# A change to a kernel

A Trainium2 kernel in raw Bass. Each change is traced through the code before it is run; then its result is given, and at the end why.

## The inputs

The reference program's inputs, by name, type and shape:

~~~text
L0_attn_x: float32 [4, 1024, 512]
L0_attn_Wq: float32 [512, 512]
L0_attn_Wk: float32 [512, 512]
L0_attn_Wv: float32 [512, 512]
L0_attn_Wo: float32 [512, 512]
L0_attn_rms_w: float32 [512]
L0_ffn_W_syn: float32 [2048, 512]
L0_ffn_b_syn: float32 [2048]
L0_ffn_W_out: float32 [512, 2048]
L0_ffn_b_out: float32 [512]
L0_ffn_gamma: float32 [512]
L0_ffn_beta: float32 [512]
~~~

## The kernel

This version passes the check below. Parts that the changes do not touch are left out, as marked.

~~~python
from contextlib import ExitStack
import concourse.bass as bass
from concourse import mybir
F32 = mybir.dt.float32
F16 = mybir.dt.float16
BF16 = mybir.dt.bfloat16
I32 = mybir.dt.int32
ALU = mybir.AluOpType
ACT = mybir.ActivationFunctionType
AX = mybir.AxisListType
P = 128
E = 512
H, DH = 16, 32
HG = H // 4
N = 2048
KB = E // P
NB = N // P
TOPK = max(1, int(N * (1.0 - 0.9)))
NT = 32
CHUNKS = 8
RING = 5
XS = 256.0
WS = 2.0 ** 14
AS = 256.0
QS = 32.0
# ... lines 26 to 34 left out
def build(nc, x, Wq, Wk, Wv, Wo, rms_w, W_syn, b_syn, W_out, b_out, gamma, beta,
          t_rot, t_dmask, t_qdec, t_kdec, t_rc, t_keep, t_ident, t_iota, out):
    ctx = ExitStack()
    with ctx:
        def sb(name, shape, dt):
            return ctx.enter_context(nc.sbuf_tensor(name, shape, dt))[:]
# ... lines 41 to 46 left out
        woutT = sb("woutT", [P, NB, E], F16)
        wo = sb("wo", [P, 2, KB, E], F16)
        rot = sb("rot", [P, CHUNKS, 3, 8], F32)
        dmask = sb("dmask", [P, H, P], F32)
        qdec = sb("qdec", [P, HG, P], F32)
        kdec = sb("kdec", [P, H], F32)
        rc = sb("rc", [P, CHUNKS, HG], F32)
        keep = sb("keep", [P, CHUNKS], F32)
        ident = sb("ident", [P, P], F32)
        ident16 = sb("ident16", [P, P], F16)
# ... lines 57 to 63 stand in the diff
        gam = sb("gam", [P, E], F32)
        bet = sb("bet", [P, E], F32)
# ... lines 66 to 69 left out
        hT = area1[:, 3 * N:4 * N].bitcast(F16).rearrange("p (b t) -> p b t", t=P)
        area2 = sb("area2", [P, 3 * KB * E], F32)
# ... lines 72 to 77 stand in the diff
        unused = Pr.rearrange("p r j c -> p (r j c)").bitcast(F16)
        pair_c = sb("pair_c", [P, 2 * E], F32)
# ... lines 80 to 83 left out
        xr, xn = xrn[:, :, 0, :], xrn[:, :, 1, :]
# ... lines 85 to 87 left out
        aT = pair_a[:, 0:E].rearrange("p (g c) -> p g c", g=HG)
        sq = pair_a[:, E:2 * E].rearrange("p (g c) -> p g c", g=HG)
        weighed = [Pr[:, 0], Pr[:, 1], aT, sq]
        state = sb("state", [P, P], F32)
# ... lines 92 to 98 stand in the diff
        st6 = sb("st6", [P, 2, 6], F32)
        seed6 = sb("seed6", [P, 4, 6], F32)
        c = sb("c", [P, 64], F32)
        names = {}
        def col(name, n=1):
            k = names.setdefault(name, sum(m for m in widths.values()))
            widths.setdefault(name, n)
            return c[:, k:k + n]
        widths = {}
        mv, ve, r256, nm = col("mv", 2), col("ve"), col("r256"), col("nm")
        mvD, veD, rD = col("mvD", 2), col("veD"), col("rD")
        mrD = col("mrD")
        veR, rstdR = col("veR"), col("rstdR")
        mhalf, half = col("mhalf"), col("half")
        xsum, xmean, xvar, eps_x = (col(k) for k in ("xsum", "xmean", "xvar", "eps_x"))
        ysum, ymean, yvar, eps_y = (col(k) for k in ("ysum", "ymean", "yvar", "eps_y"))
        none_left, crowded = col("none_left"), col("crowded")
        nt0, nt1, pre, nt2, t2 = (col(k) for k in ("nt0", "nt1", "pre", "nt2", "t2"))
        s1, s2, s3, rank, val, m8, fail, thr = (col(k) for k in ("s1", "s2", "s3", "rank", "val", "m8", "fail", "thr"))
        ndh, noff, vq = col("ndh"), col("noff"), col("vq")
        gs, so, ppp = col("gs"), col("so"), col("ppp")
# ... lines 120 to 126 stand in the diff
        rmsw = sb("rmsw", [P, KB], F32)
        syn_thr, out_thr = (pc[:, 21:22], pc[:, 22:23]), (pc[:, 46:47], pc[:, 47:48])
# ... lines 129 to 131 left out
        woutT32 = woutT.rearrange("p b n -> p (b n)").bitcast(F32)
        syn_in = [woutT32[:, 0:N], woutT32[:, N:2 * N], area1[:, 0:N], area1[:, N:2 * N]]
        out_in = [hl.rearrange("p a n -> p (a n)").bitcast(F32), area1[:, 3 * N:4 * N], syn_in[0], syn_in[1]]
        qkv_in = area2.rearrange("p (m b d) -> p m b d", m=3, b=KB)
# ... lines 136 to 141 left out
        rows4 = ctx.enter_context(nc.psum_tensor("rows4", [P, HG * 512], F32))[:]
        sbank = [rows4[:, i * 512:(i + 1) * 512] for i in range(HG)]
        p_av = sbank[3]
        p_ffn, p_wo = pb("p_ffn"), pb("p_wo")
# ... lines 146 to 149 left out
        half_ffn = [p_ffn[:, 0:E // 2], p_av[:, 0:E // 2]]
        h_flips = [proj[0], proj[1], sbank[1], sbank[2]]
        rowsums = {"syn": p_wo[:, 8:12], "out": p_wo[:, 16:20]}
        S = {k: sem(k) for k in (
            *(f"{w}_loaded{q}" for w in ("syn", "out") for q in range(4)), *(f"qkv_loaded{m}" for m in range(3)),
            "synT0", "synT2", "syn_flip", "syn_flat1", "syn_flat3", "x_flip", *(f"outT{q}" for q in range(4)),
            "ident_loaded", "ident16_ready", "rot_loaded", "b_loaded", "bb_loaded", "rows_loaded", "tables_loaded", "dmask_loaded", "wo_loaded", "constants",
            "qkv_abs", "row_ready", "row_top", "row_all", "qkv_scale", "qkv_whi0", "qkv_whi1", "qkv_whi2", "qkv_wlo",
            "bsyn_max", "bout_ready", "syn_abs", "syn_absv", "syn_sum", "syn_thr", "syn_sign", "syn_tern",
            "out_abs", "out_sum", "out_mean", "out_thr", "out_sign", *(f"out_tern{q}" for q in range(4)), "gb_scale", "gb_ready", "wo_scaled", "wo_abs", "wo_factor", "wo_high", "wo_low", "spread", "spread_root",
# ... lines 160 to 166 stand in the diff
            "ffn_done", "y_ready", "yst", "rD_ready", "yn_ready", "yg_ready", "out_ready", "out_stored", "seed", "passed")}
        block = ctx.enter_context(nc.Block())
# ... lines 169 to 173 left out
        def wait(eng, name, tile, per, n):
            value = tile.n * per + n
            if value <= 0:
                return
            eng.wait_ge(S[name], value)
        def apart(eng):
            eng.sem_inc(S["passed"], 1)
        def slot(ring, t):
            return ring[:, t.n % RING, :]
# ... lines 183 to 191 left out
        T28, T29, T30, T31 = Tile(NT // 2 - 2, 0), Tile(NT // 2 - 2, 1), Tile(NT // 2 - 1, 0), Tile(NT // 2 - 1, 1)
# ... lines 193 to 316 left out
        def _(act):
# ... lines 318 to 336 left out
            def qkv_high(m):
                act.wait_ge(S["qkv_scale"], m + 1)
                nc.scalar.activation(wqkv[:, 0, :, m * E:(m + 1) * E], qkv_in[:, m], ACT.Copy,
                                     scale=pc[:, 36 + m:37 + m]).then_inc(S[f"qkv_whi{m}"], 1)
# ... lines 341 to 362 left out
            def out_mean():
# ... lines 364 to 366 left out
            def qkv_out(b, m):
# ... lines 368 to 372 left out
                nc.scalar.activation(dst, proj[(b.par + m) % 2], ACT.Copy,
                                     scale=QS / (WS * XS)).then_inc(S["qkv_out"], 1)
# ... lines 375 to 383 left out
            def row_shift(a):
                wait(act, "r256_ready", a, 1, 1)
                nc.scalar.activation(nm, xmean, ACT.Copy, scale=r256).then_inc(S["nm_ready"], 1)
            def out_stats(d):
                wait(act, "y_ready", d, 1, 1)
                nc.scalar.activation(ymean, ysum, ACT.Copy, scale=-1.0 / E).then_inc(S["yst"], 1)
                wait(act, "yst", d, 4, 1)
                nc.scalar.activation(dump_y, net(d), ACT.Square, bias=ymean, accum_out=yvar).then_inc(S["yst"], 1)
                wait(act, "yst", d, 4, 2)
                nc.scalar.activation(veD, yvar, ACT.Identity, scale=1.0 / E, bias=eps_y).then_inc(S["yst"], 1)
            def out_shift(d):
                wait(act, "rD_ready", d, 1, 1)
                nc.scalar.activation(mrD, ymean, ACT.Copy, scale=rD).then_inc(S["yst"], 1)
            def state_scaled(t):
# ... lines 398 to 401 left out
                for g in range(HG):
                    head = slice(g * DH, (g + 1) * DH)
                    nc.scalar.activation(kvs[:, head], state[:, head], ACT.Copy,
                                         scale=rc[:, t.n % CHUNKS, g:g + 1]).then_inc(S["kvs_ready"], 1)
# ... lines 406 to 408 left out
            def guess_moved(t):
                wait(act, "sum1", t, 1, 1)
                wait(act, "nt_step", t, 5, 1)
                nc.scalar.activation(nt1, s1, ACT.Identity, scale=ndh, bias=pre).then_inc(S["nt_step"], 1)
            def guess_settled(t):
# ... lines 414 to 417 left out
                nc.scalar.activation(nt2, s2, ACT.Identity, scale=ndh, bias=pre).then_inc(S["nt_step"], 1)
                wait(act, "nt_step", t, 5, 4)
                nc.scalar.activation(t2, nt2, ACT.Copy, scale=-1.0).then_inc(S["nt_step"], 1)
            def normalised(a):
                wait(act, "nm_ready", a, 1, 1)
                wait(act, "y_ready", a, 1, -RING + 1)
# ... lines 424 to 432 left out
            def qk_high(b):
                for m in range(2):
                    wait(act, "rot_step", b, 4, 4)
                    wait(act, "kST" if m else "qST", b, 16, 0)
                    nc.scalar.activation(qks[:, m, 0], qk[:, b.par, m * E:(m + 1) * E], ACT.Copy).then_inc(S["qk_hi"], 1)
            def syn_flat(q):
                for g in range(4):
                    act.wait_ge(S["syn_flip"], 2 * q - 2 + g + 1)
                    nc.scalar.activation(wsynT[:, 4 * q + g].rearrange("p k t -> p (k t)"), flips[q][g],
                                         ACT.Copy).then_inc(S["syn_flat3"], 1)
            def prologue():
                first, second = Tile(0, 0), Tile(0, 1)
                act.dma_start(ident, t_ident).then_inc(S["ident_loaded"], 16)
# ... lines 446 to 471 left out
                syn_flat(3)
# ... lines 473 to 481 stand in the diff
                wait(act, "av_done", t, 1, 0)
# ... lines 483 to 486 left out
            def third_count(t):
                wait(act, "nt_step", t, 5, 5)
                if t.n == NT - 1:
# ... lines 490 to 494 left out
            def hidden_high(u, src):
                wait(act, "h_ready", u, 1, 1)
# ... lines 497 to 499 left out
                nc.scalar.activation(hl[:, 0, :], src, ACT.Copy).then_inc(S["hi_ready"], 1)
            def out_normalised(d):
                wait(act, "yst", d, 4, 4)
                nc.scalar.activation(net(d), net(d), ACT.Identity, scale=rD, bias=mrD).then_inc(S["yn_ready"], 1)
            def attention_out(t):
                wait(act, "av_done", t, 1, 1)
                wait(act, "al_ready", t, 1, 0)
                nc.scalar.activation(aT, heads_out, ACT.Copy).then_inc(S["aT_ready"], 1)
                wait(act, "ss_done", t, 1, 0)
                nc.scalar.activation(sq, heads_out, ACT.Square).then_inc(S["sq_ready"], 1)
# ... lines 510 to 532 left out
            def second_step():
# ... lines 534 to 548 left out
                sign("out", out_in[1], signs_b, out_thr[1])
                act.wait_ge(S["outT0"], 16)
# ... lines 551 to 556 stand in the diff
                if t.n == 0:
                    first_step()
# ... lines 559 to 576 left out
                qkv_out(b, 2)
                state_scaled(t)
# ... lines 579 to 590 stand in the diff
                wait(act, "ffn_done", T31, 1, 0)
                nc.scalar.activation(hT[:, 4 * q:4 * q + 4, :].rearrange("p b t -> p (b t)"), h_flips[q],
                                     ACT.Copy).then_inc(S["hq_high"], 1)
            def last_steps():
# ... lines 595 to 597 left out
                diagonal(T30)
                second_count(T31)
                guess_settled(T31)
                attention_high(T30)
# ... lines 602 to 608 stand in the diff
                last_high(0)
                last_high(1)
                out_normalised(T29)
                out_stats(T30)
                last_high(2)
                last_high(3)
                out_shift(T30)
                out_normalised(T30)
# ... lines 617 to 620 left out
        def _(pool):
            nc.gpsimd.memset(mhalf, -0.5).then_inc(S["constants"], 1)
            nc.gpsimd.memset(half, 0.5).then_inc(S["constants"], 1)
            nc.gpsimd.memset(ones, 1.0).then_inc(S["constants"], 1)
            nc.gpsimd.memset(ones16, 1.0).then_inc(S["constants"], 1)
# ... lines 626 to 631 left out
            def low_half(a):
                wait(pool, "xn_ready", a, 1, 1)
                wait(pool, "xh_ready", a, 1, 1)
                nc.gpsimd.tensor_tensor(xhl[:, 1, :], slot(xn, a), xhl[:, 0, :], ALU.subtract).then_inc(S["xl_ready"], 1)
# ... lines 636 to 642 stand in the diff
                q4 = qk[:, b.par, :].rearrange("p (h a e) -> p h a e", a=2, e=16)
                r4 = rt.rearrange("p (h a e) -> p h a e", a=2, e=8)
                cos = trig[:, 0, :].unsqueeze(1).unsqueeze(1).to_broadcast([P, 2 * H, 2, 8])
                for a_ in range(2):
                    sn = trig[:, 1 + a_, :].unsqueeze(1).to_broadcast([P, 2 * H, 8])
# ... lines 648 to 651 left out
            def rotary_added(b):
# ... lines 653 to 655 left out
                nc.gpsimd.tensor_tensor(q4[:, :, :, 0:8], q4[:, :, :, 0:8], r4, ALU.add).then_inc(S["rot_step"], 1)
# ... lines 657 to 663 left out
            def q_joined(t):
                wait(pool, "qST", t, 16, 16)
                wait(pool, "inter_done", t, 1, -1)
                nc.gpsimd.tensor_tensor(qTd, qkT[:, 0, 0], qkT[:, 0, 1], ALU.add).then_inc(S["qT_joined"], 1)
            def prologue():
# ... lines 669 to 686 left out
                pool.wait_ge(S["spread"], 1)
                nc.gpsimd.tensor_tensor(pc[:, 55:56], pc[:, 52:53], half, ALU.pow).then_inc(S["spread_root"], 1)
            def root_of_squares(u):
                wait(pool, "veR_ready", u, 1, 1)
                nc.gpsimd.tensor_tensor(rstdR, veR, mhalf, ALU.pow).then_inc(S["rstdR_ready"], 1)
# ... lines 692 to 695 left out
            def attention_low(u):
                wait(pool, "ah_ready", u, 1, 1)
                wait(pool, "w_out", u, 1, 2 if u.n < NT - 1 else 1)
                nc.gpsimd.tensor_tensor(ahl[:, 1], aT, ahl[:, 0], ALU.subtract).then_inc(S["al_ready"], 1)
# ... lines 700 to 705 left out
            def squares_added(t):
                wait(pool, "sq_ready", t, 1, 1)
                nc.gpsimd.tensor_tensor(sq[:, 0:2, :], sq[:, 0:2, :], sq[:, 2:4, :], ALU.add).then_inc(S["sq_sum"], 1)
                wait(pool, "sq_sum", t, 2, 1)
                nc.gpsimd.tensor_tensor(sq[:, 0, :], sq[:, 0, :], sq[:, 1, :], ALU.add).then_inc(S["sq_sum"], 1)
# ... lines 711 to 713 left out
            def out_added(d):
                wait(pool, "yg_ready", d, 1, 1)
                wait(pool, "att_added", d, 1, 1)
                if d.n < NT - 3:
                    wait(pool, "out_stored", d, 16, 0)
                nc.gpsimd.tensor_tensor(final(d), net(d), slot(xr, d), ALU.add).then_inc(S["out_ready"], 1)
            def out_threshold():
                pool.wait_ge(S["out_mean"], 1)
                nc.gpsimd.tensor_scalar(out_thr[0], scale_out, 1e-8, 0.5, ALU.add, ALU.mult).then_inc(S["out_thr"], 1)
                pool.wait_ge(S["out_thr"], 1)
                nc.gpsimd.tensor_scalar(out_thr[1], out_thr[0], -1.0, 1.0, ALU.mult, ALU.mult).then_inc(S["out_thr"], 1)
            def step(pool, i, p):
# ... lines 726 to 731 left out
                wait(pool, "kv_done", t, 1, 0)
                if t.n == 0:
                    pool.wait_ge(S["tables_loaded"], 5 * 16)
                nc.gpsimd.tensor_tensor(vd.rearrange("p (h e) -> p h e", h=H),
# ... lines 736 to 744 stand in the diff
                    power(r256, ve, "r256_ready")
                if t.n == 0:
                    out_threshold()
# ... lines 748 to 755 stand in the diff
                    wait(pool, "ln_stat", a, 4, 4)
# ... lines 757 to 763 stand in the diff
                    squares_added(t)
# ... lines 765 to 768 left out
                if t.n == 0:
                    rotary(b)
                    rotary_added(b)
                    pool.wait_ge(S["bb_loaded"], 3 * 16)
                    nc.gpsimd.tensor_scalar(boutx, boutx, XS, 1.0, ALU.mult, ALU.mult).then_inc(S["bout_ready"], 1)
                    pool.wait_ge(S["bout_ready"], 1)
# ... lines 775 to 783 left out
            def last_steps():
                wait(pool, "h_ready", T30, 1, 1)
# ... lines 786 to 805 left out
        def _(pe):
            after = {(1, 0): ("qkv_out", 2), (1, 1): ("qkv_out", 3), (0, 3): ("qkv_out", 6), (0, 4): ("qkv_out", 5),
                     (1, 3): ("z_out", 4), (1, 4): ("z_out", 3)}
            def row_flipped(k):
# ... lines 810 to 815 left out
                nc.tensor.transpose(p_ffn[0:1, at:at + P], pc[:, c0:c0 + 1], ident).then_inc(S["row_ready"], 1)
            def row_spread(k):
                pe.wait_ge(S["row_top"], k + 1)
                spread = p_wo[:, k:k + 1] if k < 4 else p_ffn[:, 0:1]
                nc.tensor.matmul(spread, ones[0:1, :], tops[0:1, k:k + 1], start=True,
                                 stop=True).then_inc(S["row_all"], 1)
            def sums_spread(w):
# ... lines 823 to 828 left out
                nc.tensor.matmul(rowsums[w], ones, pc[:, c0:c0 + 4], start=True, stop=True).then_inc(S[f"{w}_sum"], 1)
            def syn_flipped(q):
                for g in range(4):
                    if q == 3:
                        pe.wait_ge(S["syn_flat1"], g + 1)
                    for k in range(KB):
                        at = slice(g * E + k * P, g * E + (k + 1) * P)
                        for n, signs in enumerate((syn_other[q], syn_t[q])):
                            pe.wait_ge(S["syn_sign"], q - 1 + n + 1)
                            last = nc.tensor.matmul(flips[q][g][:, k * P:(k + 1) * P], signs[:, at], ident16,
                                                    start=n == 0, stop=n == 1)
                    last.then_inc(S["syn_flip"], 1)
            def x_flipped(a):
                for l, name in enumerate(("xh_ready", "xl_ready")):
                    wait(pe, name, a, 1, 1)
                    for k in range(KB):
                        last = nc.tensor.matmul(x_flips[a.n][l][:, k * P:(k + 1) * P], xhl[:, l, k * P:(k + 1) * P],
                                                ident16, start=True, stop=True)
                    last.then_inc(S["x_flip"], 1)
            def projection(b, n, between=None):
# ... lines 849 to 858 left out
                if n < 3:
                    halves = ((0, 0), (1, 0), (0, 1)) if b.n == 0 else ((0, 0), (0, 1), (1, 0))
                    terms = [(k, l, w) for l, w in halves for k in range(KB)] if b.n == 0 else [
# ... lines 862 to 873 left out
                for m, (k, w) in enumerate(pairs):
# ... lines 875 to 878 left out
                    last = nc.tensor.matmul(bank, xT[:, b.par, k, :], w, start=m == 0, stop=m == len(pairs) - 1)
                last.then_inc(S["qkv_done" if n < 3 else "z_done"], 1)
# ... lines 881 to 914 left out
            def head_out(b, i):
                return sbank[i][rows32((i - b) % 4), 0:P]
            def scores(t):
                wait(pe, "qST", t, 16, 16)
                wait(pe, "kST", t, 16, 16)
# ... lines 920 to 925 stand in the diff
                            last = nc.tensor.matmul(sbank[i][:, b * P:(b + 1) * P], qkT[rows32(i), 1, l, b, :],
                                                    qkT[rows32(i), 0, m, b, :], start=l + m == 0, stop=l == 1)
                last.then_inc(S["scores_done"], 1)
            def values(t):
                wait(pe, "P_ready", t, 4, 4)
                for b in range(HG):
                    for i in range(HG):
                        h = 4 * b + i
                        last = nc.tensor.matmul(head_out(b, i), v[:, t.par, h * DH:(h + 1) * DH], weighed[i][:, b, :],
                                                start=t.n == 0, stop=True, skip_group_check=True)
                last.then_inc(S["av_done"], 1)
            def earlier_values(t):
# ... lines 938 to 940 left out
                for b in range(HG):
                    for i in range(HG):
                        last = nc.tensor.matmul(head_out(b, i), state[rows32(i), b * DH:(b + 1) * DH], qTd[rows32(i), b, :],
                                                start=True, stop=False, skip_group_check=True)
                last.then_inc(S["inter_done"], 1)
            def state_added(t):
                wait(pe, "vd_ready", t, 1, 1)
                wait(pe, "sq_ready", t, 1, 1)
                for h in range(H):
                    b, i = h // 4, h % 4
                    last = nc.tensor.matmul(sbank[2][rows32(i), b * DH:(b + 1) * DH],
                                            qk[:, t.par, E + h * DH:E + (h + 1) * DH],
                                            vd[:, h * DH:(h + 1) * DH], start=True, stop=True)
# ... lines 954 to 973 stand in the diff
                for q in (0, 2, 3):
                    pe.wait_ge(S[f"outT{q}"], 16)
                for k in range(2 * NB):
# ... lines 977 to 980 left out
                    if k == NB:
                        wait(pe, "loT", d, 16, 16)
                    for cols in (slice(0, P), slice(2 * P, E)):
                        nc.tensor.matmul(p_ffn[:, cols], hT[:, k, :], woutT[:, k % NB, cols],
                                         start=k == 0 and cols.start == 0, stop=False, skip_group_check=True)
                pe.wait_ge(S["outT1"], 16)
                for k in range(2 * NB):
                    last = nc.tensor.matmul(p_ffn[:, P:2 * P], hT[:, k, :], woutT[:, k % NB, P:2 * P],
                                            start=False, stop=k == 2 * NB - 1, skip_group_check=True)
                last.then_inc(S["ffn_done"], 1)
            def network_low(d, between=None):
                wait(pe, "loT", d, 16, 16)
# ... lines 993 to 1011 stand in the diff
                nc.tensor.matmul(sbank[0][:, 0:1], sq[:, 0, :], ones[:, 0:1], start=True, stop=True).then_inc(S["ss_done"], 1)
# ... lines 1013 to 1043 left out
            def last_failures():
                wait(pe, "fail_ready", T31, 1, 1)
# ... lines 1046 to 1052 stand in the diff
                wait(pe, "z_out", T31, 4, 4)
                wait(pe, "P_ready", T31, 4, 4)
                for k in range(4):
                    last = nc.tensor.transpose(h_flips[q][:, k * P:(k + 1) * P],
                                               z[:, 1, (4 * q + k) * P:(4 * q + k + 1) * P], ident)
                last.then_inc(S["hq_flip"], 1)
            def last_network(q, name):
                pe.wait_ge(S[name], q + 1)
                wait(pe, "y_ready", T31, 1, 0)
# ... lines 1062 to 1068 left out
            def last_halves():
                pe.wait_ge(S["hq_low"], 4)
                for l in range(2):
                    for at in (0, NB):
                        for k in range(NB - 4, NB):
                            last = network_half(at, k, l)
                    last.then_inc(S["ffn_done"], 1)
# ... lines 1076 to 1101 left out
        def _(dve):
            done = [0]
            def then(ins):
                done[0] += 1
                ins.then_inc(S["seed"], 1)
                dve.wait_ge(S["seed"], done[0])
# ... lines 1108 to 1118 left out
            def qkv_factor(m):
                dve.wait_ge(S["row_all"], m + 1)
                bound, pow_, scale = pc[:, 27 + m:28 + m], pc[:, 33 + m:34 + m], pc[:, 36 + m:37 + m]
# ... lines 1122 to 1124 left out
                nc.vector.tensor_scalar(scale, scale, WS, None, ALU.mult).then_inc(S["qkv_scale"], 1)
            def qkv_weights():
# ... lines 1127 to 1141 left out
                then(nc.vector.tensor_scalar(ppp, ppp, QS ** -3, None, ALU.mult))
# ... lines 1143 to 1147 left out
            def wo_factor():
                dve.wait_ge(S["row_all"], 5)
                then(nc.vector.tensor_scalar(pc[:, 59:60], p_ffn[:, 0:1], 1e-30, None, ALU.max))
# ... lines 1151 to 1156 stand in the diff
                dve.wait_ge(S["qkv_scale"], m + 1)
                nc.vector.scalar_tensor_tensor(wqkv[:, 1, :, m * E:(m + 1) * E], qkv_in[:, m], pc[:, 36 + m:37 + m],
                                               wqkv[:, 0, :, m * E:(m + 1) * E], ALU.mult,
                                               ALU.subtract).then_inc(S["qkv_wlo"], 1)
            def biases():
                dve.wait_ge(S["b_loaded"], 16)
                then(nc.vector.tensor_reduce(pc[:, 40:41], bs16, AX.X, ALU.max))
                then(nc.vector.tensor_reduce(pc[:, 42:43], bs16, AX.X, ALU.min))
                then(nc.vector.tensor_scalar(pc[:, 42:43], pc[:, 42:43], -1.0, None, ALU.mult))
                nc.vector.tensor_tensor(pc[:, 40:41], pc[:, 40:41], pc[:, 42:43], ALU.max).then_inc(S["bsyn_max"], 1)
# ... lines 1167 to 1190 left out
            def row_stats(a):
                dve.wait_ge(S[f"x_loaded{a.par}"], a.half * 16 + 16)
                nc.vector.bn_stats(st6[:, 0, :], slot(xr, a)).then_inc(S["ln_stat"], 1)
# ... lines 1194 to 1196 left out
                nc.vector.tensor_scalar(ve, mv[:, 1:2], LN_EPS, 1.0 / (XS * XS), ALU.add, ALU.mult).then_inc(S["ln_stat"], 2)
# ... lines 1198 to 1200 left out
            def z_chunk(b, n):
# ... lines 1202 to 1204 left out
                nc.vector.scalar_tensor_tensor(z[:, b.par, n * 512:(n + 1) * 512], proj[(b.par + 3 + turn(b, n)) % 2], gs,
                                               gb[:, n * 512:(n + 1) * 512], ALU.mult, ALU.add).then_inc(S["z_out"], 1)
# ... lines 1207 to 1209 left out
            def prologue():
# ... lines 1211 to 1213 left out
                nc.vector.tensor_copy(ident16, ident).then_inc(S["ident16_ready"], 1)
# ... lines 1215 to 1233 left out
                nc.vector.tensor_scalar(pc[:, 52:53], pc[:, 51:52], 1e-30, None, ALU.max).then_inc(S["spread"], 1)
# ... lines 1235 to 1238 left out
                nc.vector.scalar_tensor_tensor(nt0, pc[:, 55:56], -1.2816, pc[:, 56:57], ALU.mult,
                                               ALU.add).then_inc(S["guess_ready"], 1)
                wo_factor()
            def wo_high():
                dve.wait_ge(S["wo_factor"], 1)
                nc.vector.tensor_scalar(wo[:, 0], wo_in, pc[:, 58:59], None, ALU.mult).then_inc(S["wo_high"], 1)
            def wo_low():
                dve.wait_ge(S["wo_high"], 1)
                dve.wait_ge(S["wo_factor"], 1)
                nc.vector.scalar_tensor_tensor(wo[:, 1], wo_in, pc[:, 58:59], wo[:, 0], ALU.mult,
                                               ALU.subtract).then_inc(S["wo_low"], 1)
            def ternary_of_signs(q, n):
                dve.wait_ge(S["out_sign"], n)
                if q < 3:
                    nc.vector.tensor_tensor(out_t[q], out_t[q], signs_b, ALU.add).then_inc(S[f"out_tern{q}"], 1)
                else:
                    for l in range(2):
                        part = out_t[q][:, l * N // 2:(l + 1) * N // 2]
                        nc.vector.tensor_tensor(part, part, halves_3[l], ALU.add).then_inc(S["out_tern3"], 1)
            def probs(t, i):
                wait(dve, "scores_done", t, 1, 1)
                if i < 2:
                    wait(dve, *(("sum2", t, 1, 1) if t.n == NT - 1 else ("sum3", t, 1, 1)))
                else:
                    wait(dve, "al_ready", t, 1, 0)
                    wait(dve, "ss_done", t, 1, 0)
                nc.vector.scalar_tensor_tensor(weighed[i], sbank[i].rearrange("p (b c) -> p b c", b=HG), ppp, dmask4[:, i],
# ... lines 1266 to 1288 stand in the diff
                wait(dve, "top_step", t, 12, 0)
                for n in range(4 * k, 4 * k + 4):
                    nc.vector.max(cand[:, 0, 8 * n:8 * n + 8], masked[:, n * SEG:(n + 1) * SEG]).then_inc(S["seg_done"], 1)
            def flags(u, counted):
                wait(dve, "fail_all", u, 1, 1)
                nc.vector.tensor_copy(failint[0:1, 0:1], counted).then_inc(S["fail_count"], 1)
            def state_moved(u):
                wait(dve, "kv_done", u, 1, 1)
                wait(dve, "kvs_ready", u, 4, 4)
                kp = keep[:, u.n % CHUNKS:u.n % CHUNKS + 1]
                nc.vector.scalar_tensor_tensor(state, sbank[2][:, 0:P], kp, kvs, ALU.mult, ALU.add).then_inc(S["state_ready"], 1)
            def mean_square(u):
                wait(dve, "ss_done", u, 1, 1)
                nc.vector.tensor_scalar(veR, sbank[0][:, 0:1], 1.0 / E, LN_EPS, ALU.mult, ALU.add).then_inc(S["veR_ready"], 1)
            def threshold(u):
                wait(dve, "fail_count", u, 1, 1)
# ... lines 1305 to 1324 left out
            def next_guess(u):
                nc.vector.tensor_scalar(vq, val, -0.25, None, ALU.mult).then_inc(S["guess_step"], 1)
                wait(dve, "guess_step", u, 1, 1)
                nc.vector.scalar_tensor_tensor(nt0, nt0, 0.75, vq, ALU.mult, ALU.add).then_inc(S["guess_ready"], 1)
            def hidden(u, dst):
                wait(dve, "thr_ready", u, 1, 1)
                nc.vector.scalar_tensor_tensor(dst, z[:, u.par, :], thr, z[:, u.par, :], ALU.is_ge,
# ... lines 1332 to 1338 stand in the diff
                    dve.wait_ge(S["out_tern1"], 1)
                wait(dve, "yst", d, 4, 0)
                nc.vector.scalar_tensor_tensor(net(d), p_ffn, so, slot(xn, d), ALU.mult, ALU.add,
                                               accum_out=ysum).then_inc(S["y_ready"], 1)
# ... lines 1343 to 1348 left out
            def selection(t, between=None):
                wait(dve, "sum3", t, 1, 1)
                nc.vector.tensor_scalar(rank, s3, -0.5, TOPK - N / 2, ALU.mult, ALU.add).then_inc(S["top_step"], 1)
# ... lines 1352 to 1370 left out
                nc.vector.tensor_scalar(failed, none_left, crowded, None, ALU.max).then_inc(S["fail_ready"], 1)
# ... lines 1372 to 1393 left out
            def following_step():
# ... lines 1395 to 1408 left out
                probs(t, 2)
# ... lines 1410 to 1415 stand in the diff
                attention_added(u)
                selection(t)
                z_chunk(b, 2)
            def step(dve, i, p):
# ... lines 1420 to 1423 left out
                z_chunk(t, 3)
# ... lines 1425 to 1440 stand in the diff
                    return
# ... lines 1442 to 1461 left out
            def last_low(q):
                dve.wait_ge(S["hq_high"], q + 1)
                nc.vector.tensor_tensor(hT[:, NB + 4 * q:NB + 4 * q + 4, :].rearrange("p b t -> p (b t)"), h_flips[q],
                                        hT[:, 4 * q:4 * q + 4, :].rearrange("p b t -> p (b t)"),
                                        ALU.subtract).then_inc(S["hq_low"], 1)
            def last_steps():
# ... lines 1468 to 1475 stand in the diff
                network_out(T29)
                attention_normalised(T30)
# ... lines 1478 to 1485 left out
                attention_added(T30)
# ... lines 1487 to 1493 stand in the diff
                last_hidden(0)
                network_out(T30)
# ... lines 1496 to 1500 left out
                last_low(2)
# ... lines 1502 to 1508 stand in the diff
                    nc.vector.scalar_tensor_tensor(part, half_ffn[l], so, part, ALU.mult, ALU.add).then_inc(S["y_ready"], 1)
                    wait(dve, "y_ready", T31, 1, l + 1)
# ... lines 1511 to 1514 left out
                wait(dve, "rD_ready", T30, 1, 1)
                nc.vector.tensor_scalar(veD, mvD[:, 1:2], LN_EPS * XS * XS, None, ALU.add).then_inc(S["half_stat"], 1)
                nc.vector.scalar_tensor_tensor(last, last, mvD[:, 0:1], gam, ALU.subtract, ALU.mult).then_inc(S["t_ready"], 1)
                dve.wait_ge(S["t_ready"], 1)
                wait(dve, "rD_ready", T31, 1, 1)
                wait(dve, "att_added", T31, 1, 1)
                nc.vector.scalar_tensor_tensor(last, last, rD, slot(xr, T31), ALU.mult, ALU.add).then_inc(S["out_ready"], 1)
# ... lines 1522 to 1570 left out
~~~

## The check

Each version is built for the chip and then run in the instruction-level simulator with its race detector on. The run must end, and the outputs must be finite and agree with the reference within bounds. A version can fail by a data race, a semaphore race, a deadlock, NaN or inf, wrong values, a read of memory that it has not written, or a refusal by the build. The simulator fills memory that was never written with NaN and refuses most reads of bytes that still belong to an earlier tile. The race detector takes semaphore waits and drains, with what follows from them, as order. Queue order serves between TensorE's matmuls and transposes, except in the row-tile case below; on another engine it does not order a compute instruction's write after an earlier compute instruction's read, whatever the distance. It also counts as data races, when nothing orders them, two engines on one PSUM bank and 32-partition quadrant, reads included; two matmuls from different row tiles of one tiling mode into one bank and quadrant; and two Pool instructions in which different Q7 cores both read or both write the same 16 partitions, the cores being counted from each operand's start partition. A wait on an engine's compute instruction covers its earlier compute instructions. Most reads of SBUF or PSUM bytes last written under another tensor's name are refused, padding included.

## Change 1, to the kernel above

~~~diff
--- before.py
+++ after.py
@@ -57,7 +57,7 @@
         iota = sb("iota", [P, RANKS], F32)
         ones = sb("ones", [P, P], F32)
         ones16 = sb("ones16", [P, P], BF16)
-        diag = sb("diag", [P, P], BF16)
+        diag = sb("diag", [P, P], F32)
         ahl = sb("ahl", [P, 2, KB, P], F16)
         gb = sb("gb", [P, N], F32)
         boutx = sb("boutx", [P, E], F32)
@@ -72,6 +72,7 @@
         qks = area2[:, 2048:3072].bitcast(F16).rearrange("p (m l n) -> p m l n", m=2, l=2)
         qkT = area2[:, 3072:4096].bitcast(F16).rearrange("p (m l b c) -> p m l b c", m=2, l=2, b=HG)
         qTd = area2[:, 4096:4608].rearrange("p (g c) -> p g c", g=HG)
+        dump_x, dump_y = (area2[:, 4608 + 256 * n:4864 + 256 * n].bitcast(BF16) for n in range(2))
         qk = area2[:, 0:2048].rearrange("p (r n) -> p r n", r=2)
         v = sb("v", [P, 2, E], F32)
         Pr = sb("Pr", [P, 2, 4, P], F32)
@@ -92,7 +93,6 @@
         kvs = sb("kvs", [P, P], F32)
         pair_b = sb("pair_b", [P, 2 * E], F32)
         y, o = pair_b[:, 0:E], pair_b[:, E:2 * E]
-        dump_x, dump_y = sb("dump_x", [P, E], BF16), sb("dump_y", [P, E], BF16)
         cand = sb("cand", [P, 2, SEGS * 8], F32)
         top = sb("top", [P, RANKS], F32)
         sel = sb("sel", [P, RANKS], F32)
@@ -120,7 +120,7 @@
         scale_syn, scale_out = col("scale_syn"), col("scale_out")
         fb8 = col("fb8", 8)
         tops = col("tops", 5)
-        step_up, mant, att_factor, wo_back = col("step_up"), col("mant"), col("att_factor"), col("wo_back")
+        wo_back, wo_units, out_units = col("wo_back"), col("wo_units"), col("out_units")
         failed = fail.bitcast(BF16)[:, 0:1]
         failint = sb("failint", [P, 1], I32)
         pc = sb("pc", [P, 64], F32)
@@ -160,7 +160,7 @@
             "x_loaded0", "x_loaded1", "ln_stat", "r256_ready", "nm_ready", "xn_ready", "xh_ready", "xl_ready", "xT_ready",
             "qkv_done", "z_done", "qkv_out", "z_out", "rot_step", "vd_ready", "beta_added", "xnb_ready",
             "qT_joined", "qTd_ready", "qk_hi", "qk_lo", "qST", "kST", "scores_done", "P_ready", "inter_done", "av_done",
-            "aT_ready", "factor_step", "diag_ready", "factors_spread", "an_ready", "ah_ready", "al_ready", "sq_ready", "kv_done", "ss_done", "veR_ready", "rstdR_ready", "wo_done", "att_added",
+            "aT_ready", "units_ready", "wo_seeded", "ffn_seeded", "diag_ready", "factors_spread", "an_ready", "ah_ready", "al_ready", "sq_ready", "kv_done", "ss_done", "veR_ready", "rstdR_ready", "wo_done", "att_added",
             "sq_sum", "kvs_ready", "state_ready",
             "guess_step", "guess_ready", "sum1", "sum2", "sum3", "nt_step", "w_out", "seg_done", "top_step",
             "hq_ready", "hq_flip", "hq_high", "hq_low", "half_stat", "t_ready", "fail_ready", "fail_all", "fail_count", "general", "thr_ready", "h_ready", "hi_ready", "lo_ready", "hiT", "loT",
@@ -473,9 +473,21 @@
                 wo_rows()
                 sums("out", (2, 3, 1, 0))
             def diagonal(u):
-                wait(act, "factor_step", u, 3, 1)
+                wait(act, "rstdR_ready", u, 1, 1)
                 wait(act, "factors_spread", u, 1, 0)
-                nc.scalar.activation(diag, ident, ACT.Copy, scale=step_up).then_inc(S["diag_ready"], 1)
+                nc.scalar.activation(diag, ident, ACT.Copy, scale=rstdR).then_inc(S["diag_ready"], 1)
+            def projection_seeded(u):
+                wait(act, "att_added", u, 1, 0)
+                if u.n == 1:
+                    act.wait_ge(S["bb_loaded"], 3 * 16)
+                    act.wait_ge(S["wo_factor"], 1)
+                nc.scalar.activation(p_wo, bet, ACT.Copy, scale=wo_units).then_inc(S["wo_seeded"], 1)
+            def network_seeded(d):
+                wait(act, "y_ready", d, 1, 0)
+                if d.n == 1:
+                    act.wait_ge(S["bout_ready"], 1)
+                    act.wait_ge(S["units_ready"], 1)
+                nc.scalar.activation(p_ffn, boutx, ACT.Copy, scale=out_units).then_inc(S["ffn_seeded"], 1)
             def first_count(t):
                 wait(act, "guess_ready", t, 1, 1)
                 wait(act, "z_out", t, 4, 4)
@@ -551,6 +563,7 @@
                 sign("out", out_in[1], out_t[1], out_thr[0])
                 normalised(a)
                 attention_out(t)
+                projection_seeded(t)
                 qk_high(b)
             def step(act, i, p):
                 a, b, t, u, d = (stage(i, p, k) for k in (2, 1, 0, -1, -2))
@@ -579,12 +592,14 @@
                 if a:
                     row_stats(a)
                 out_stats(d)
+                network_seeded(u)
                 if a:
                     row_shift(a)
                     normalised(a)
                 attention_out(t)
                 out_shift(d)
                 out_normalised(d)
+                projection_seeded(t)
                 qk_high(b)
             def last_high(q):
                 act.wait_ge(S["hq_flip"], q + 1)
@@ -602,7 +617,9 @@
                 hidden_high(T30, z[:, 0, :])
                 third_count(T31)
                 out_stats(T29)
+                network_seeded(T30)
                 attention_out(T31)
+                projection_seeded(T31)
                 out_shift(T29)
                 diagonal(T31)
                 attention_high(T31)
@@ -636,7 +653,8 @@
             def biases(a):
                 wait(pool, "xl_ready", a, 1, 1)
                 nc.gpsimd.tensor_tensor(slot(xn, a), slot(xn, a), boutx, ALU.add).then_inc(S["xnb_ready"], 1)
-                nc.gpsimd.tensor_tensor(slot(xr, a), slot(xr, a), bet, ALU.add).then_inc(S["beta_added"], 1)
+                if a.n == 0:
+                    nc.gpsimd.tensor_tensor(slot(xr, a), slot(xr, a), bet, ALU.add).then_inc(S["beta_added"], 1)
             def rotary(b):
                 wait(pool, "qkv_out", b, 3, 2)
                 trig = rot[:, b.n % CHUNKS]
@@ -736,9 +754,6 @@
                                         v[:, t.par, :].rearrange("p (h e) -> p h e", h=H),
                                         kdec.unsqueeze(2).to_broadcast([P, H, DH]), ALU.mult).then_inc(S["vd_ready"], 1)
                 if t.n == 1:
-                    wait(pool, "h_ready", u, 1, 1)
-                    biases(t)
-                if t.n == 1:
                     q_joined(t)
                 if a and t.n < 2:
                     wait(pool, "ln_stat", a, 4, 4)
@@ -748,8 +763,6 @@
                 if u:
                     hidden_low(u, z[:, u.par, :])
                     attention_low(u)
-                if t.n == 2:
-                    biases(t)
                 if t.n > 1:
                     rotary(b)
                 if a and t.n > 1:
@@ -757,7 +770,7 @@
                     power(r256, ve, "r256_ready")
                 if d:
                     out_root(d)
-                if t.n > 1:
+                if b.n == NT - 1:
                     biases(b)
                 if t.n == 1:
                     rotary(b)
@@ -920,6 +933,8 @@
                 wait(pe, "sq_ready", t, 1, 0)
                 wait(pe, "state_ready", t, 1, 0)
                 wait(pe, "veR_ready", t, 1, 0)
+                wait(pe, "fail_count", t, 1, 0)
+                wait(pe, "an_ready", t, 1, 0)
                 for b in range(HG):
                     for l, m in ((0, 0), (0, 1), (1, 0)):
                         for i in range(HG):
@@ -954,20 +969,18 @@
                 last.then_inc(S["kv_done"], 1)
             def failures(u):
                 wait(pe, "fail_ready", u, 1, 1)
-                if u.n == 0:
-                    pe.wait_ge(S["out_mean"], 1)
-                wait(pe, "att_added", u, 1, 0)
-                nc.tensor.matmul(p_wo[:, 0:1], ones16, failed, start=True, stop=True).then_inc(S["fail_all"], 1)
+                wait(pe, "sq_ready", u, 1, 1)
+                nc.tensor.matmul(sbank[1][:, 0:1], ones16, failed, start=True, stop=True).then_inc(S["fail_all"], 1)
             def factors_spread(u):
                 wait(pe, "diag_ready", u, 1, 1)
-                nc.tensor.matmul(p_wo[:, P:2 * P], ones16, diag, start=True, stop=True).then_inc(S["factors_spread"], 1)
+                nc.tensor.matmul(sbank[1][:, P:2 * P], ones, diag, start=True, stop=True).then_inc(S["factors_spread"], 1)
             def network_high(d, between=None, at=10):
                 wait(pe, "hiT", d, 16, 16)
-                wait(pe, "y_ready", d, 1, 0)
+                wait(pe, "ffn_seeded", d, 1, 0)
                 for k in range(NB):
                     if k == at and between:
                         between()
-                    nc.tensor.matmul(p_ffn, hT[:, k, :], woutT[:, k, :], start=k == 0, stop=False)
+                    nc.tensor.matmul(p_ffn, hT[:, k, :], woutT[:, k, :], start=False, stop=False, skip_group_check=True)
             def first_network(u):
                 d = Tile(0, 0)
                 wait(pe, "hiT", d, 16, 16)
@@ -993,19 +1006,23 @@
                 for k in range(NB):
                     if k == 4 and between:
                         between()
-                    last = nc.tensor.matmul(p_ffn, hT[:, NB + k, :], woutT[:, k, :], start=False, stop=k == NB - 1)
+                    last = nc.tensor.matmul(p_ffn, hT[:, NB + k, :], woutT[:, k, :], start=False, stop=k == NB - 1,
+                                            skip_group_check=True)
                 last.then_inc(S["ffn_done"], 1)
             def attention_projected(u, between=None):
                 wait(pe, "ah_ready", u, 1, 1)
                 if u.n == 0:
                     pe.wait_ge(S["wo_low"], 1)
+                    pe.wait_ge(S["out_mean"], 1)
+                wait(pe, "wo_seeded", u, 1, 0)
                 terms = [(l, w, g) for l, w in ((0, 0), (0, 1), (1, 0)) for g in range(HG)]
                 for m, (l, w, g) in enumerate(terms):
                     if l and g == 0 and between:
                         between()
                     if l and g == 0:
                         wait(pe, "al_ready", u, 1, 1)
-                    last = nc.tensor.matmul(p_wo, ahl[:, l, g, :], wo[:, w, g, :], start=m == 0, stop=m == len(terms) - 1)
+                    last = nc.tensor.matmul(p_wo, ahl[:, l, g, :], wo[:, w, g, :], start=m == 0 and u.n == 0,
+                                            stop=m == len(terms) - 1, skip_group_check=True)
                 last.then_inc(S["wo_done"], 1)
             def squares_summed(t):
                 wait(pe, "sq_sum", t, 2, 2)
@@ -1046,7 +1063,7 @@
                 wait(pe, "veR_ready", T31, 1, 1)
                 nc.tensor.matmul(sbank[0][:, 1:2], ones16, failed, start=True, stop=True).then_inc(S["fail_all"], 1)
             def last_sums():
-                wait(pe, "att_added", T31, 1, 0)
+                wait(pe, "sq_ready", T31, 1, 1)
                 factors_spread(T31)
             def last_flipped(q):
                 pe.wait_ge(S["hq_ready"], q + 1)
@@ -1151,6 +1168,7 @@
                 pow2(pc[:, 60:61], pc[:, 59:60])
                 then(nc.vector.reciprocal(pc[:, 58:59], pc[:, 60:61]))
                 then(nc.vector.tensor_scalar(wo_back, pc[:, 60:61], 1.0 / (AS * WS), None, ALU.mult))
+                then(nc.vector.tensor_scalar(wo_units, pc[:, 58:59], AS * WS, None, ALU.mult))
                 nc.vector.tensor_scalar(pc[:, 58:59], pc[:, 58:59], WS, None, ALU.mult).then_inc(S["wo_factor"], 1)
             def qkv_low(m):
                 dve.wait_ge(S[f"qkv_whi{m}"], 1)
@@ -1266,23 +1284,14 @@
                                                ALU.mult, ALU.mult).then_inc(S["P_ready"], 1)
             def attention_added(u):
                 wait(dve, "wo_done", u, 1, 1)
-                wait(dve, "beta_added", u, 1, 1)
-                wait(dve, "factor_step", u, 3, 3)
-                nc.vector.scalar_tensor_tensor(slot(xr, u), p_wo, att_factor, slot(xr, u), ALU.mult,
+                if u.n == 0:
+                    wait(dve, "beta_added", u, 1, 1)
+                nc.vector.scalar_tensor_tensor(slot(xr, u), p_wo, wo_back, slot(xr, u), ALU.mult,
                                                ALU.add).then_inc(S["att_added"], 1)
-            def factors(u):
-                wait(dve, "rstdR_ready", u, 1, 1)
-                wait(dve, "diag_ready", u, 1, 0)
-                nc.vector.tensor_scalar(step_up.bitcast(I32), rstdR.bitcast(I32), 0x7F800000, None,
-                                        ALU.bitwise_and).then_inc(S["factor_step"], 1)
-                nc.vector.tensor_scalar(mant.bitcast(I32), rstdR.bitcast(I32), 0x007FFFFF, 0x3F800000, ALU.bitwise_and,
-                                        ALU.bitwise_or).then_inc(S["factor_step"], 1)
-                wait(dve, "factor_step", u, 3, 2)
-                nc.vector.tensor_scalar(att_factor, mant, wo_back, None, ALU.mult).then_inc(S["factor_step"], 1)
             def attention_normalised(u):
                 wait(dve, "factors_spread", u, 1, 1)
                 wait(dve, "aT_ready", u, 1, 1)
-                spread = p_wo[:, P:2 * P].unsqueeze(1).to_broadcast([P, HG, P])
+                spread = sbank[1][:, P:2 * P].unsqueeze(1).to_broadcast([P, HG, P])
                 nc.vector.scalar_tensor_tensor(aT, spread, AS, aT, ALU.mult, ALU.mult).then_inc(S["an_ready"], 1)
             def segments(t, k):
                 wait(dve, "w_out", t, 1, 1)
@@ -1332,7 +1341,8 @@
                                                ALU.mult).then_inc(S["h_ready"], 1)
             def network_out(d):
                 wait(dve, "ffn_done", d, 1, 1)
-                wait(dve, "xnb_ready", d, 1, 1)
+                if d.n == 0:
+                    wait(dve, "xnb_ready", d, 1, 1)
                 if d.n < NT - 3:
                     wait(dve, "out_ready", d, 1, 0)
                 if d.n == 0:
@@ -1410,6 +1420,8 @@
                 dve.wait_ge(S["out_mean"], 1)
                 then(nc.vector.scalar_tensor_tensor(so, scale_out, 0.5 * XS / 16384.0, pc[:, 43:44], ALU.mult,
                                                     ALU.mult))
+                then(nc.vector.tensor_scalar(so, so, 1e-20, None, ALU.max))
+                nc.vector.reciprocal(out_units, so).then_inc(S["units_ready"], 1)
                 probs(t, 3)
                 ternary_of_signs(1, 9)
                 z_chunk(b, 1)
@@ -1425,16 +1437,12 @@
                 if t.n > 2:
                     state_moved(u)
                     mean_square(u)
-                flags(u, p_wo[0:1, 0:1])
+                flags(u, sbank[1][0:1, 0:1])
                 if t.n <= 2:
                     state_moved(u)
                     mean_square(u)
-                if t.n > 2:
-                    factors(u)
                 threshold(u)
                 next_guess(u)
-                if t.n <= 2:
-                    factors(u)
                 hidden(u, z[:, u.par, :])
                 if t.n == 1:
                     following_step()
@@ -1468,8 +1476,7 @@
                 z_chunk(T31, 3)
                 state_moved(T30)
                 mean_square(T30)
-                flags(T30, p_wo[0:1, 0:1])
-                factors(T30)
+                flags(T30, sbank[1][0:1, 0:1])
                 threshold(T30)
                 next_guess(T30)
                 hidden(T30, z[:, 0, :])
@@ -1487,7 +1494,6 @@
                 segments(T31, 2)
                 segments(T31, 3)
                 selection(T31, lambda: mean_square(T31))
-                factors(T31)
                 attention_normalised(T31)
                 flags(T31, sbank[0][0:1, 1:2])
                 threshold(T31)
@@ -1502,7 +1508,7 @@
                 last_low(3)
                 attention_added(T31)
                 last = net(T31)
-                wait(dve, "xnb_ready", T31, 1, 1)
+                dve.wait_ge(S["xnb_ready"], 2)
                 for l in range(2):
                     part = last[:, l * E // 2:(l + 1) * E // 2]
                     wait(dve, "ffn_done", T31, 1, l + 1)
~~~

### Trace

1. Hunks in order.
 - `diag` becomes F32.
 - `dump_x` and `dump_y` move into `area2` columns 4608:4864 and 4864:5120, and the two old tensors go.
 - Columns `step_up, mant, att_factor` go; `wo_units, out_units` come.
 - Semaphore `factor_step` goes; `units_ready, wo_seeded, ffn_seeded` come.
 - `diagonal` scales by `rstdR`; `projection_seeded` writes `p_wo`, `network_seeded` writes `p_ffn`, with their calls on ScalarE.
 - Pool `biases` runs only for tile 0 and tile 31, with beta only for tile 0; the `h_ready` wait at t=1 goes.
 - `scores` gains `fail_count` and `an_ready` waits.
 - `failures` and `factors_spread` move from `p_wo` to `sbank[1]`.
 - `network_high`, `network_low` and `attention_projected` accumulate onto the seeds.
 - `last_sums` waits on `sq_ready`.
 - On VectorE, `factors` goes, `wo_back` replaces `att_factor`, `flags` reads `sbank[1]`, and tile 31 waits `xnb_ready` 2.

2. Space and dump bytes. `area2` holds 3·4·512 = 6144 fp32; the dumps end at 5120, and 256 fp32 make 512 bf16, the old shape. `qTd` ends at 4608, so the printed views do not overlap. `qkv_in[:, 2]` covers 4096:6144. `qkv_high(2)` and `qkv_low(2)` read it and feed the projections through `qkv_whi2` and `qkv_wlo`. `network_out(0)` lies downstream of those, so `dump_y` is ordered. The first `dump_x` write sits in unprinted lines; the printed ScalarE call is in the steady step, past the projections. Nothing reads either dump. SBUF shrinks by 2 KiB and grows by 256 bytes.

3. Has the arithmetic changed? Before, a power-of-two part of `rstdR` went through the diagonal and the mantissa through `att_factor`. Now the whole factor goes through `ones` times `diag`, both fp32 and both [128,128]. The output is 128 columns of one bank. RMS-normalised values are at most about √512 = 22.6, times AS = 256 about 5800, inside fp16. The descale `wo_back = pc60/(AS*WS)` is then complete. `wo_units = pc58*AS*WS` is taken before `pc58` is multiplied by WS, so the two multiply to 1 and `bet` returns exactly once. Likewise `boutx*out_units*so = boutx`; the 1e-20 floor on `so` prevents a division by zero.

4. Do the seeds survive? The Trainium skill's PSUM page says that ScalarE writes leave `has_written` alone and that a matmul without the first flag adds only where the bit is set. On `p_wo`, tile 0 uses `start=m == 0 and u.n == 0` over all 512 columns, setting every bit. The later start=True writers were `failures` and `factors_spread`, and both moved away. The "out" row sums also start in `p_wo`, but tile 0 now waits `out_mean`, which follows them. On `p_ffn`, `first_network` clears with columns 0:128, then sets 256:512 and finally 128:256. All 512 columns are set, and printed later users keep start False. Row flips and `row_spread(4)` feed `wo_factor` in the VectorE prologue, earlier than `first_network`. Both seeds land on set bits.

5. Seed counts. `projection_seeded` runs for 1, then 2..30, then 31; `attention_projected(u)` asks for u.n. For u=1 the count is 1, for 31 it is 31. The seed for u waits `att_added >= u.n`, so VectorE has read `p_wo` of u-1. `network_seeded` runs for 1..29 in steps and 30 at the end; `network_high(d)` asks d.n, and each seed waits `y_ready >= u.n`. The first uses wait `bb_loaded` 48, `wo_factor`, `bout_ready` and `units_ready`. `wo_units` is an earlier VectorE instruction than the `wo_factor` increment. Each bank passes between engines by semaphores.

6. Can the seed wait lock? `projection_seeded(T31)` waits for `attention_added(T30)`, which needs `wo_done` 31. That projection needs `wo_seeded` 30, given a step earlier, and `ah_ready` from `attention_high(T30)`, printed earlier on ScalarE. `qk_high(b)` is behind the wait, but it feeds scores of the next step. No cycle shows; the PE and VectorE step orders are partly left out.

7. Biases. `xnb_ready` now counts tile 0 as 1 and tile 31 as 2, matching `dve.wait_ge(S["xnb_ready"], 2)`; tile 0's call is unprinted. Tile 31 is unseeded in `p_ffn` and takes its bias from Pool; its beta comes by the `p_wo` seed, so nothing is added twice. For middle tiles `network_out` reads `xn` without an `xnb_ready` wait. The order from `xn_ready` and `xl_ready` through projection, `hidden` and `ffn_done` covers ScalarE's write and Pool's read in `low_half`.

8. The bank `sbank[1]`. `failures(u)` waits `sq_ready(u)`, after both ScalarE reads of the heads and after `values(u)`, so clearing bits there loses no partial sum. `scores(t)` waits `fail_count >= t.n` and `an_ready >= t.n`, closing both VectorE reads of tile t-1. At t=0 both waits vanish, with no flags to protect.

9. Does `factors_spread(u)` collide with `flags(u)`? For t>2 the order is `mean_square(u)` then `flags(u, sbank[1][0:1, 0:1])`. The chain `veR_ready`, `rstdR_ready`, `diag_ready` starts before `flags`. The removed `factor_step` wait used to put the diagonal after it. So the named waits alone do not order the PE write against the VectorE read in one bank. ScalarE's queue must be checked.

10. `first_count(t)` waits `guess_ready` at t.n+1, which comes from `next_guess(u)`, behind `flags(u)` on VectorE. In the printed ending, `diagonal(T30)` stands directly before `second_count(T31)` and `guess_settled(T31)`. The first count and `guess_moved(T31)` are needed for those and are not printed between, so they lie ahead in lines 595 to 597. ScalarE has then already passed the guess wait when it issues the diagonal. That corrects step 9: flags, guess, diagonal, spread is an ordered chain. The steady step's place of `diagonal` is unprinted.

11. Do `scores` waits lock PE? `scores(t)` now requires `failures(u)` and `factors_spread(u)` ahead of it on PE; that order is unprinted. On VectorE, `attention_normalised(T30)` directly follows `network_out(T29)`, ahead of the lines where probabilities of T31 can stand. `probs(t, 0)` also needs the third count, or for T31 the second, behind the diagonal on ScalarE. The printed queues agree with the needed order.

12. Ending and reuse. Tile 31's flags use `sbank[0]`. `last_flipped(2)` overwrites `sbank[1]` only after `hq_ready` 3, behind `attention_normalised(T31)` on VectorE. `rstdR` for u+1 needs `ss_done`, behind scores and therefore `an_ready(u)`. `diag` is guarded by `factors_spread`.

13. No certain fault was found. The riskiest access is the spread matmul beside `flags` in `sbank[1]`, closed by `wait(act, "guess_ready", t, 1, 1)` ahead of the diagonal. The leftover risk is a race or deadlock in unprinted queue order. The forecast is a pass.

Verdict before the run: it passes the check (chance of passing: 75 in 100).

### Result

The version failed with a data race.

~~~text
PsumBankConflict: PSUM bank conflict (core 0): PE WRITE(rows4) and the earlier DVE READ(rows4) both use PSUM bank 3, partitions 0-31, and nothing orders them: the earlier instruction is DVE instruction #237 and engine PE is only synchronized with DVE instructions through #236.
Prior Instruction I-13310 : DVE TensorCopy wait:S[fail_all]>=3 out=[dt.int32@failint_set:[[1, 1], [1, 1]]] in=[dt.float32@rows4_set+512:[[2048, 1], [1, 1]]]  update:S[fail_count]++1
Current Instruction I-5721 :  PE Matmult wait:S[diag_ready]>=3 out=[dt.float32@rows4_set+640:[[2048, 128], [1, 128]]] in=[dt.float32@diag_set:[[128, 128], [1, 128]], dt.float32@ones_set:[[128, 128], [1, 128]]] start_tensor_calc=True stop_tensor_calc=True tile_size=(128, 128) tile_position=(0, 0)  update:S[factors_spread]++1
~~~

## Trying a fix

Step 9 found it: PE's write at `rows4_set+640`, waiting `diag_ready>=3`, is `factors_spread` of tile 2. It is synchronized only through DVE #236, while `flags`, reading `rows4_set+512`, is #237. The spread must wait for `fail_count`, except tile 31's own, which comes later from `sbank[0]`.

~~~diff
--- before.py
+++ after.py
@@ -974,4 +974,5 @@
             def factors_spread(u):
                 wait(pe, "diag_ready", u, 1, 1)
+                wait(pe, "fail_count", u, 1, 1 if u.n < NT - 1 else 0)
                 nc.tensor.matmul(sbank[1][:, P:2 * P], ones, diag, start=True, stop=True).then_inc(S["factors_spread"], 1)
             def network_high(d, between=None, at=10):
~~~

The wait at u.n + 1 puts the `flags(u)` read before the spread write. The read was already complete in the failing run, so `failures` preceded the spread there. Tile 31 asks only 31, because its flags follow `attention_normalised(T31)` and a count of 32 would lock. The remaining risks are a different left-out PE order at T30, or a later race that this stop hid. These weigh less than the direct cure. Chance of passing: 82 in 100.

The patched version passed the check.

The run confirms that the conflict is gone and that no deadlock or other fault shows; it says nothing of a chip, where the patched version was not run. The patch cures the fault at the PE write. It gives up the overlap of the spread with `flags(u)`. For t<=2 the wait adds no order, since `flags` stands before `mean_square` there.

## Why change 1 failed

The rule comes from the check: a PE write and a VectorE read in one PSUM bank and quadrant need an order, even at different columns. Before the change `diagonal` waited for `factor_step`, and `factors(u)` followed `flags` in both branches. On the chip the results can be wrong (not run): the Trainium skill's PSUM page reports that such overlap raises `PSUM_COLLISION` and that colliding reads mostly return wrong data.

The trace in hindsight. Step 9 had the pair and the lost `factor_step` link. Step 10 discarded it wrongly: "That corrects step 9: flags, guess, diagonal, spread is an ordered chain." That took the order of `last_steps` for the steady `step`, and step 13 made it the closing line, although step 10 itself noted that the steady place was not printed.

The printed waits of `diagonal` are only `rstdR_ready` and `factors_spread`; neither covers `flags` when t>2. The VectorE code shows the two orders, `mean_square(u)` ahead of `flags` under `if t.n > 2:` and behind it under `if t.n <= 2:`. Running t=2 and t=3 by hand shows coverage at the first and a gap at the second.

Step 8 orders both reads only against the next `scores`, not against the spread of the same tile. Step 11 rests on the ending's order too, but its conclusion that the new waits of `scores` do not lock held: the patched version ran to the end.

To carry over. When a removed block carried the semaphore that ordered a PSUM read before another engine's write to the same bank, trace the replacement wait to its VectorE instruction and check that it comes after the read in every branch, here t<=2 and t>2, or that another chain of waits orders the two accesses. Do not close the gap with a queue order taken from the epilogue.
